# A change to a kernel

A Trainium2 kernel in raw Bass for eight cores. Each change is traced through the code before it is run; then its result is given, and at the end why.

## The inputs

From the reference program:

~~~python
kernel_name = 'mk_macaron_d1_jaxref_4096_70c49c'
~~~

The reference program's inputs, by name, type and shape, before any split over the cores:

~~~text
L0_attn_x: float32 [2, 4096, 4096]
L0_attn_Wq: float32 [4096, 4096]
L0_attn_Wk: float32 [128, 4096]
L0_attn_Wv: float32 [128, 4096]
L0_attn_Wo: float32 [4096, 4096]
L0_ffn_W_base: float32 [4096, 4096]
L0_ffn_b_base: float32 [4096]
L0_ffn_W_router: float32 [8, 4096]
L0_ffn_A: float32 [8, 16, 4096]
L0_ffn_B: float32 [8, 4096, 16]
~~~

## The kernel

This version passes the check below. Parts that the changes do not touch are left out, as marked.

~~~python
import numpy as np
import concourse.bass as bass
import concourse.mybir as mybir
from concourse.bass_utils import run_bass_kernel_spmd
from contextlib import ExitStack
F32 = mybir.dt.float32
BF16 = mybir.dt.bfloat16
AX = mybir.AxisListType
ALU = mybir.AluOpType
ACT = mybir.ActivationFunctionType
D = 4096
NC = 32
H = 32
DH = 128
OWN = 1024
EXT = 1536
NKC = EXT // 128
SCALE = 1.0 / float(np.sqrt(128.0))
EPS = 1e-5
AW = 56784
def resh(ap, shape):
    names = [chr(97 + i) for i in range(len(shape))]
    return ap.rearrange("p (" + " ".join(names) + ") -> p " + " ".join(names),
                        **{n: s for n, s in zip(names, shape)})
class Region:
    def __init__(self, t, off, words):
        self.t, self.off, self.end = t, off, off + words
    def f32(self, words, shape=None):
        o = self.off
        self.off += words
        assert self.off <= self.end, (self.off, self.end)
        ap = self.t[:, o:o + words]
        return resh(ap, shape) if shape else ap
    def bf16(self, n, shape=None):
        ap = self.f32((n + 1) // 2).bitcast(BF16)
        return resh(ap, shape) if shape else ap
    def sub(self, words):
        o = self.off
        self.off += words
        assert self.off <= self.end, (self.off, self.end)
        return Region(self.t, o, words)
    def again(self):
        return Region(self.t, self.off, self.end - self.off)
def program(T):
    nc = bass.Bass("TRN2", target_bir_lowering=False, dynamic_dma_scratch_size=2048)
    dt = lambda n, s, d=F32, k="ExternalInput": nc.dram_tensor(n, s, d, kind=k).ap()
    xp_h = dt("xp", [12, 128, D])
# ... lines 48 to 54 left out
    wr_h = dt("wr", [128, NC * 8])
    bs_h = dt("bs", [128, D])
    bb_h = dt("bb", [128, NC])
    cos_h = dt("cosx", [3, 128, 512])
    sin_h = dt("sinx", [3, 128, 512])
    a01_h = dt("a01", [128, 16])
    vm_h = dt("vm", [128, NKC])
    eye_h = dt("eye", [128, 128])
# ... lines 63 to 66 left out
    E = ctx.enter_context
    arena = E(nc.sbuf_tensor("arena", [128, AW], F32))
    PS = E(nc.psum_tensor("PS", [128, 4096], F32))
# ... lines 70 to 73 left out
    cst = root.sub(1488)
    XCR = [root.sub(8192) for _ in range(3)]
    OR = root.sub(16384)
    WR = [root.sub(2048) for _ in range(3)]
    SGR = root.sub(4096)
    KVR = root.sub(4096)
    xc = [r.again().bf16(NC * 512, (NC, 512)) for r in XCR]
    wring = [r.bf16(NC * 128, (NC, 128)) for r in WR]
    stg_r = SGR.again()
    stg = [stg_r.f32(2048) for _ in range(2)]
# ... lines 84 to 89 left out
    bh = cst.f32(NC)
    vmf = cst.f32(NKC)
    vmb = cst.bf16(NKC)
    a01 = cst.f32(16)
    eyef = cst.f32(128)
    rst = cst.f32(NC * 8)
# ... lines 96 to 116 left out
    f1 = dict(ar=f_ar, acc1=o1.f32(1536), acc2=o1.f32(1536))
# ... lines 118 to 131 left out
    OT = OR.again().bf16(2 * H * 512, (2, H, 512))
# ... lines 133 to 137 left out
    f2.update(acc1=kv2.f32(1024), acc2=kv2.f32(1024), sqs=[kv2.f32(512) for _ in range(2)],
              rh=kv2.f32(1024))
    FF = {"f1": f1, "wo": f2, "f2": f2}
    kvr = KVR.again()
    krb = kvr.bf16(EXT)
    vext = kvr.bf16(NKC * 130, (NKC, 130))
    tab = [[kvr.f32(512) for _ in range(2)] for _ in range(2)]
    tab = {0: tab[0], 1: tab[1], 2: tabh}
    att = XCR[2].again()
    sgb = [att.bf16(3072) for _ in range(2)]
    rt1 = [att.f32(512) for _ in range(2)]
    rt2 = [att.f32(512) for _ in range(2)]
    qrb = [att.bf16(512) for _ in range(2)]
    utm = [att.f32(128) for _ in range(4)]
    obf = [att.bf16(128) for _ in range(8)]
    usm = [att.f32(8) for _ in range(2)]
    x2v = XCR[2].again().f32(8192)
    xbuf = [KVR.again().f32(4096), x2v[:, 0:4096], x2v[:, 4096:8192], SGR.again().f32(4096)]
    up0 = XCR[0].again().f32(8192)
    x2s = [up0[:, 4096 + k * 1024:4096 + (k + 1) * 1024] for k in range(4)]
    x2s += [x2v[:, k * 1024:(k + 1) * 1024] for k in range(8)]
    upo = OR.again().f32(8192)
    x2s += [upo[:, k * 1024:(k + 1) * 1024] for k in range(8)]
    xc3 = [xc[0], xc[2]]
    NAMES = ["cst", "setup", "cast", "rcopy", "pcopy", "hwcopy", "acczero",
             "moments", "sqrt", "normed", "turned", "mturn", "dmul", "hwt", "evac", "acc",
             "mlow", "mrcol", "mhwt", "mk", "mout", "mstat",
             "sq", "meanback", "varback", "ln", "rs1", "tables", "kvhalf", "krope", "vmul", "vdone",
             "mkv", "mvt", "c1v", "c1p", "mq", "rope", "qadd", "msc", "sig", "mav", "comb", "mtr", "ocopy",
             "c2v", "c2p"]
    NAMES += ["stg%d" % k for k in range(2)] + ["xa%d" % k for k in range(4)] + ["xb%d" % k for k in range(4)]
    NAMES += ["xs%d" % k for k in range(4)] + ["st%d" % k for k in range(4)]
    NAMES += ["rg%d" % k for k in range(8)] + ["ry%d" % k for k in range(20)] + ["cs%d" % k for k in range(2)]
    S = {n: E(nc.semaphore("s_" + n)) for n in NAMES}
    C = {n: 0 for n in NAMES}
    def up(name, key, by=1):
        C[name] += by
        T[name, key] = C[name]
        return S[name], by
    def at(name, key):
        return S[name], T.get((name, key), 1)
    TK, TV, TQ, TO, TF = 32, 33, 34, 66, 98
    halves = [(0, 0), (0, 1), (1, 0), (1, 1), ("wa", 0), ("wa", 1), (2, 0), (2, 1), ("bs", 0), ("bs", 1)]
    halves += [(k, hf) for k in range(3, TO + 7) for hf in range(2)] + [("wa2", 0), ("wa2", 1)]
    halves += [(TO + 7, 0), (TO + 7, 1), ("bs2", 0), ("bs2", 1)]
    halves += [(k, hf) for k in range(TO + 8, TF + 32) for hf in range(2)]
    HALF = {key: m for m, key in enumerate(halves)}
    def half_src(key):
        k, hf = key
        cols = slice(hf * 2048, (hf + 1) * 2048)
        if k in ("wa", "wa2"):
            return wa_h[:, cols]
        if k in ("bs", "bs2"):
            return bs_h[:, cols]
        if k < TK:
            return wb_h[k][:, cols]
        if k == TK:
            return wk_h[:, cols]
        if k == TV:
            return wv_h[:, cols]
        if k < TO:
            return wq_h[k - TQ][:, cols]
        if k < TF:
            return wo_h[k - TO][:, cols]
        return wb_h[k - TF][:, cols]
    def half_dst(key):
        k, hf = key
        ch = slice(hf * 16, (hf + 1) * 16)
        if k == "wa":
            return f1["ar"][:, ch, 0:128]
        if k == "wa2":
            return f2["ar"][:, ch, 0:128]
        if k == "bs":
            return resh(f1["bb"], (NC, 128))[:, ch, :]
        if k == "bs2":
            return resh(f2["bb"], (NC, 128))[:, ch, :]
        return wring[k % 3][:, ch, :]
# ... lines 215 to 222 left out
    EV = [("f1",) + p for p in order1] + [("wo",) + p for p in ordero] + [("f2",) + p for p in order2]
    EN = {key: n for n, key in enumerate(EV)}
    MM = [("f1",) + p for p in order1] + [("wo",) + p for p in ordero] + [("f2",) + p for p in prods2]
    MN = {key: n for n, key in enumerate(MM)}
    def bank_of(key):
        base = {"f1": 0, "wo": 96, "f2": 96}[key[0]]
        return (MN[key] - base) % 4
    def before_in_bank(key):
        n = MN[key] - 4
        return MM[n] if n >= 0 and (key[0] != "wo" or n >= 96) else None
    tile_last = {}
    for of in range(32):
        tile_last[of] = ("mk", ("f1", of, 2 if of < 29 else 1))
        tile_last[TO + of] = ("mout", ("wo", of, 1))
        tile_last[TF + of] = ("mk", ("f2", of, 1))
    tile_last[TK] = ("mkv", (1, 0))
    tile_last[TV] = ("mkv", (1, 1))
    for h in range(H):
        tile_last[TQ + h] = ("mq", 2 * h + 1)
    xslot = [0, 1, 2, 0, 1, 2, 0, 1, 2, 0, 3, 0]
    x1_seq = [(t, c) for t in (2, 0, 1) for c in range(0, NC, 2)]
    x1_slot = [n % 8 if n < 32 else n % 4 for n in range(48)]
    x1_after, nx = [], 8
    for n in range(48):
        x1_after.append([])
        while nx < 48 and nx - (8 if nx < 36 else 4) <= n:
            x1_after[n].append(nx)
            nx += 1
    x1_of = {}
    for n, (t, c) in enumerate(x1_seq):
        x1_of[(t, c)] = x1_of[(t, c + 1)] = n
    c1 = lambda n: "c1p" if n % 4 == 3 else "c1v"
    MB = {2: (6, 4), 0: (7, 5), 1: (6, 4)}
    x2_seq = [(t, c) for t in range(2) for c in range(0, NC, 2)]
    x2_slot = [n if n < 12 else 12 + (n - 12) % 8 for n in range(32)]
    x2_after, nx = [], 20
    for n in range(32):
# ... lines 260 to 268 left out
    NU = 2 * H
    SC_AT = [13, 15, 18, 23, 26, 29]
    SB = [(2,), (3,), (4,), (5,), (0, 1), (6, 7)]
    AV_AT = {0: 0, 4: 1, 16: 2, 21: 3}
    kv_bank = {2: (0, 1), 0: (2, 3), 1: (4, 5)}
    def ext_slot(e):
        return 8 + e if e < 2 else (e - 2 if e < 10 else e)
    def s_col(j, p):
        if 2 <= j <= 5:
            return (j - 2) * 512 + p * 128
        if j < 2:
            return 2048 + j * 256 + p * 128
        return 2560 + (j - 6) * 256 + (p - 2) * 128
    def sc_bank(u, k):
        return 2 + (6 * u + k) % 3
    def sync(sy):
        sy.dma_start(out=eyef, in_=eye_h).then_inc(*up("cst", 0, 16))
        sy.dma_start(out=bh, in_=bb_h).then_inc(*up("cst", 1, 16))
        sy.dma_start(out=vmf, in_=vm_h).then_inc(*up("cst", 2, 16))
        sy.dma_start(out=a01, in_=a01_h).then_inc(*up("cst", 3, 16))
        sy.dma_start(out=rst, in_=wr_h).then_inc(*up("cst", 4, 16))
        def half(*key):
            m = HALF[key]
            if m >= 2:
                sy.wait_ge(*at("cast", m - 2))
            if m in (10, 11):
                sy.wait_ge(*at("normed", 10))
            sy.dma_start(out=stg[m % 2], in_=half_src(key)).then_inc(*up("stg%d" % (m % 2), m, 16))
        def tile(k):
            half(k, 0)
            half(k, 1)
        def piece(i):
            k = xslot[i]
            if i == 10:
                sy.wait_ge(*at("cast", HALF[("bs", 1)]))
            earlier = [j for j in range(i) if xslot[j] == k]
            if earlier:
                sy.wait_ge(*at("normed", earlier[-1]))
            sy.dma_start(out=xbuf[k][:, 0:2048], in_=xp_h[i][:, 0:2048]).then_inc(*up("xa%d" % k, i, 16))
            sy.dma_start(out=xbuf[k][:, 2048:4096], in_=xp_h[i][:, 2048:4096]).then_inc(*up("xb%d" % k, i, 16))
        def residual(n):
            if n >= len(EV):
                return
            stage, of, t = EV[n]
            k = n % 4
            if stage == "wo" and n - 96 < 4:
                sy.wait_ge(*at("mq", NU - 1))
            elif n >= 4:
                sy.wait_ge(*at("st%d" % k, n - 4))
                before, before_of, _ = EV[n - 4]
                if before != "f2":
                    sy.wait_ge(*at("sq", n - 4))
                    if before_of < 29:
                        sy.wait_ge(*at("acc", ("a1", n - 4)))
            if stage == "f2":
                m = EN["wo", of, t]
                sy.wait_ge(*at("st%d" % (m % 4), m))
            src = {"f1": xr_h, "wo": x1h, "f2": x2h}[stage]
            sy.dma_start(out=FF[stage]["xs"][k], in_=src[t, of]).then_inc(*up("xs%d" % k, n, 16))
        def x1_load(n):
# ... lines 329 to 331 left out
            if earlier:
                sy.wait_ge(*at(c1(earlier[-1]), earlier[-1]))
            for of in (c, c + 1):
                m = EN["f1", of, t]
                sy.wait_ge(*at("st%d" % (m % 4), m))
            if n < 8:
                sy.wait_ge(*at("hwcopy", ("f1", 2)))
                sy.wait_ge(*at("mturn", (10, 3)))
                sy.wait_ge(*at("normed", 11))
            sy.dma_start(out=resh(ring4[k], (2, 512)), in_=x1h[t, c:c + 2].rearrange("c p n -> p c n")
                         ).then_inc(*up("rg%d" % k, n, 16))
        def x1_loads_behind(first, count):
            for n in range(first, first + count):
                for m in x1_after[n]:
                    x1_load(m)
        for i in range(4):
            piece(i)
        tile(0)
        tile(1)
        half("wa", 0)
        half("wa", 1)
        tile(2)
        for i in range(4, 8):
            piece(i)
        half("bs", 0)
        half("bs", 1)
        for n in range(4):
            residual(n)
        for i in range(8, 12):
            piece(i)
            if i > 8:
                residual(i - 5)
        for n in range(7, 10):
            residual(n)
        tile(3)
        for n in range(10, 13):
            residual(n)
        tile(4)
        tile(5)
        n = 13
        for of in range(3, 29):
            if of + 3 < 32:
                tile(of + 3)
            for t in range(3):
                residual(n)
                n += 1
                if of == 25:
                    for m in ((0, 1, 2, 3), (4, 5), (6, 7))[t]:
                        x1_load(m)
        def residual1(n):
            if n < 96:
                residual(n)
        tile(TK)
        residual1(91)
# ... lines 386 to 398 left out
        x1_loads_behind(26, 3)
        def table(t, j, earlier):
            sy.wait_ge(*at("mk", ("f1", 31, 1)))
            if earlier is not None:
                sy.wait_ge(*at("tables", (earlier, 1)))
            sy.dma_start(out=csr[2 * j], in_=cos_h[t]).then_inc(*up("cs%d" % j, (t, 0), 16))
            sy.dma_start(out=csr[2 * j + 1], in_=sin_h[t]).then_inc(*up("cs%d" % j, (t, 1), 16))
# ... lines 406 to 438 left out
        def x2_loads_behind(first, count):
            for n in range(first, first + count):
                for m in x2_after[n]:
                    x2_load(m)
        def residualo(n):
            if n < 160:
                residual(n)
        n = 101
        for of in range(1, 29):
# ... lines 448 to 489 left out
        for n in range(164, 167):
            residual(n)
        tile(TF + 5)
        for n in range(167, 171):
            residual(n)
        n = 171
        for of in range(3, 32):
            if of > 3 and of + 3 < 32:
                tile(TF + of + 3)
            for t in range(2):
                if (of, t) != (3, 0):
                    residual(n)
                    n += 1
            if of == 3:
                tile(TF + 6)
    def gpsimd(q):
        q.wait_ge(*at("acczero", "f1"))
        q.drain()
        last_sum = {}
        def store(stage, of, t, sums=True):
            n = EN[stage, of, t]
            f = FF[stage]
            xs = f["xs"][n % 4]
            dst = {"f1": x1h, "wo": x2h, "f2": out_h}[stage]
            q.wait_ge(*at("evac", n))
            q.dma_start(out=dst[t, of], in_=xs).then_inc(*up("st%d" % (n % 4), n, 16))
            if sums:
                a1 = f["acc1"][:, tk(t)]
                a2 = f["acc2"][:, tk(t)]
                if (stage, t) in last_sum:
                    q.wait_ge(*at("acc", ("a2", last_sum[stage, t])))
                q.tensor_tensor(a1, a1, xs, ALU.add).then_inc(*up("acc", ("a1", n)))
                q.wait_ge(*at("sq", n))
                q.tensor_tensor(a2, a2, f["sqs"][n % 2], ALU.add).then_inc(*up("acc", ("a2", n)))
                last_sum[stage, t] = n
# ... lines 525 to 527 left out
        for of in range(3, 29):
            for t in range(3):
                store("f1", of, t)
        def center1(first, count):
            for n in range(first, first + count):
                if n % 4 == 3:
                    t, c = x1_seq[n]
                    q.wait_ge(*at("rg%d" % x1_slot[n], n))
                    q.wait_ge(*at("meanback", ("f1", t)))
                    q.wait_ge(*at("mk", ("f1", 31, t)))
                    q.tensor_tensor(xc[t][:, c:c + 2, :], resh(ring4[x1_slot[n]], (2, 512)),
                                    f1["acc1"][:, tk(t)].unsqueeze(1).broadcast_to([128, 2, 512]),
                                    ALU.subtract).then_inc(*up("c1p", n))
# ... lines 541 to 556 left out
        for u in range(NU):
# ... lines 558 to 560 left out
            q.tensor_tensor(qrb[u % 2], rt1[u % 2], rt2[u % 2], ALU.add).then_inc(*up("qadd", u))
        q.wait_ge(*at("acczero", "wo"))
        q.drain()
        store("wo", 0, 0)
        store("wo", 0, 1)
        for of in range(1, 29):
# ... lines 567 to 593 left out
        for of, t in order2:
# ... lines 595 to 597 left out
    def scalar(a):
        def cast(*key, parts=1, behind=None):
            m = HALF[key]
            k, hf = key
            if behind is not None:
                a.wait_ge(*behind)
            a.wait_ge(*at("stg%d" % (m % 2), m))
            if not isinstance(k, str) and k >= 3 and hf == 0:
                a.wait_ge(*at(*tile_last[k - 3]))
            src, dst = resh(stg[m % 2], (16, 128)), half_dst(key)
            n = 16 // parts
            for j in range(parts - 1):
                a.activation(dst[:, j * n:(j + 1) * n, :], src[:, j * n:(j + 1) * n, :], ACT.Copy)
            a.activation(dst[:, 16 - n:16, :], src[:, 16 - n:16, :], ACT.Copy).then_inc(*up("cast", m))
        def tile(k, parts=1):
            cast(k, 0, parts=parts)
            cast(k, 1, parts=parts)
        def deviation(i):
            a.wait_ge(*at("moments", i))
            a.activation(std[i % 2], meanvar[i % 2][:, 1:2], ACT.Sqrt, bias=eps4, scale=4.0).then_inc(*up("sqrt", i))
        def turned(i):
            t, p = i // 4, i % 4
            for g in range(4):
                a.wait_ge(*at("mturn", (i, g)))
                a.activation(xc[t][:, 8 * g:8 * g + 8, p * 128:(p + 1) * 128],
                             resh(bankh(6 + g % 2)[:, 0:1024], (8, 128)), ACT.Copy).then_inc(*up("turned", (i, g)))
        def gate(stage, t):
            if stage == "f2":
                a.wait_ge(*at("mrcol", t))
                if t > 0:
                    a.wait_ge(*at("hwt", (stage, t - 1)))
                a.activation(rcol, bank(6)[:, 0:4], ACT.Copy).then_inc(*up("rcopy", t))
            a.wait_ge(*at("dmul", (stage, t)))
            a.activation(p1, dm, ACT.Sigmoid, scale=2.0)
            a.activation(p2, dm, ACT.Sigmoid, scale=-2.0).then_inc(*up("pcopy", (stage, t)))
        def hwcopy(stage, t):
            a.wait_ge(*at("mhwt", (stage, t)))
            a.activation(FF[stage]["hw"][:, tk(t)], bankh(4)[:, 0:512], ACT.Copy).then_inc(*up("hwcopy", (stage, t)))
        def sq(stage, of, t):
            n = EN[stage, of, t]
            f = FF[stage]
            a.wait_ge(*at("evac", n))
            if stage == "wo" and n - 96 < 2:
                a.wait_ge(*at("acczero", "wo"))
            elif n >= 2:
                a.wait_ge(*at("acc", ("a2", n - 2)))
            a.activation(f["sqs"][n % 2], f["xs"][n % 4], ACT.Square).then_inc(*up("sq", n))
        def late(stage, of, t):
            n = EN[stage, of, t]
            f = FF[stage]
            s = f["sqs"][n % 2].bitcast(BF16)
            a.wait_ge(*at("evac", n))
            ps, po, pt = EV[n - 2]
            if po < 29:
                a.wait_ge(*at("acc", ("a2", n - 2)))
            else:
                a.wait_ge(*at("mstat", (ps, pt, po - 29)))
            a.activation(s[:, 0:512], f["xs"][n % 4], ACT.Copy)
            a.activation(s[:, 512:1024], f["xs"][n % 4], ACT.Square).then_inc(*up("sq", n))
        def stat(stage, t, mb):
            f = FF[stage]
            a.wait_ge(*at("mstat", (stage, t, 2)))
            a.activation(f["acc1"][:, tk(t)], bank(mb), ACT.Copy)
            a.activation(f["acc2"][:, tk(t)], bank(mb), ACT.Square).then_inc(*up("meanback", (stage, t)))
        for i in range(3):
            deviation(i)
            turned(i)
        cast(0, 0)
        deviation(3)
        turned(3)
        cast(0, 1)
        tile(1)
        a.wait_ge(*at("cst", 4))
        a.activation(f1["ar"][:, :, 128:136], resh(rst, (NC, 8)), ACT.Copy)
        cast("wa", 0)
        cast("wa", 1)
        tile(2)
        gate("f1", 0)
        hwcopy("f1", 0)
        for i in range(4, 8):
            deviation(i)
            turned(i)
        cast("bs", 0)
        cast("bs", 1)
        for of in range(3):
            sq("f1", of, 0)
        deviation(8)
        gate("f1", 1)
        hwcopy("f1", 1)
        for of in range(3):
            deviation(9 + of)
            turned(8 + of)
            sq("f1", of, 1)
        turned(11)
        tile(3)
        gate("f1", 2)
        hwcopy("f1", 2)
        for of in range(3):
            sq("f1", of, 2)
        tile(4)
        for of in range(3, 29):
            tile(of + 2)
            for t in range(3):
# ... lines 701 to 716 left out
        def rs1(t):
            a2 = f1["acc2"][:, tk(t)]
            a.wait_ge(*at("varback", ("f1", t)))
            a.activation(a2, a2, ACT.Ln, bias=eps1, scale=1.0).then_inc(*up("ln", ("f1", t)))
            a.wait_ge(*at("ln", ("f1", t)))
            a.activation(a2, a2, ACT.Exp, scale=-0.5).then_inc(*up("rs1", t))
# ... lines 723 to 727 left out
        def ocopy(u):
            a.wait_ge(*at("mtr", u))
            if u == 0:
                a.wait_ge(*at("vdone", 1))
                for of, t in ((31, 0), (31, 2), (31, 1), (30, 1), (29, 1)):
                    n = EN["f1", of, t]
                    a.wait_ge(*at("st%d" % (n % 4), n))
                a.wait_ge(*at("c1p", 47))
            a.activation(OT[:, u % 2, u // 2, :], bankh(7)[:, 0:512], ACT.Copy).then_inc(*up("ocopy", u))
        def sigmoid(u, k):
            a.wait_ge(*at("msc", (u, k)))
            if u >= 2:
                a.wait_ge(*at("mav", (u - 2, 3)))
            a.activation(sgb[u % 2][:, k * 512:(k + 1) * 512], bank(sc_bank(u, k)), ACT.Sigmoid,
                         scale=SCALE).then_inc(*up("sig", (u, k)))
# ... lines 743 to 755 left out
        for of in range(1, 29):
# ... lines 757 to 781 left out
        def rs2(t):
            rh = f2["rh"][:, tk(t)]
            a.wait_ge(*at("varback", ("wo", t)))
            a.activation(rh, f2["acc2"][:, tk(t)], ACT.Ln, bias=eps4, scale=4.0).then_inc(*up("ln", ("wo", t)))
            a.wait_ge(*at("ln", ("wo", t)))
            a.activation(rh, rh, ACT.Exp, scale=-0.5).then_inc(*up("rs1", ("wo", t)))
# ... lines 788 to 796 left out
        for of in range(3, 30):
# ... lines 798 to 801 left out
    def vector(v):
        v.memset(onesb, 1.0 / D)
        v.memset(onesf, 1.0 / D)
        v.memset(one1, 1.0)
        v.memset(eps1, EPS)
        v.memset(eps4, 4.0 * EPS)
        v.wait_ge(*at("cst", 4))
        v.tensor_copy(idb, eyef).then_inc(*up("setup", 1))
        v.tensor_copy(vmb, vmf)
        v.drain()
        v.tensor_scalar(bh, bh, 0.5, None, ALU.mult)
        v.memset(f1["acc1"], 0.0)
        v.memset(f1["acc2"], 0.0).then_inc(*up("acczero", "f1"))
        def normalise(i):
            j, k = i % 2, xslot[i]
            x = xbuf[k]
            for g in range(8):
                if g == 0:
                    v.wait_ge(*at("xa%d" % k, i))
                if g == 4:
                    v.wait_ge(*at("xb%d" % k, i))
                v.bn_stats(stats[j][:, g, :], x[:, g * 512:(g + 1) * 512])
            v.drain()
            v.bn_aggr(meanvar[j], stats[j]).then_inc(*up("moments", i))
            v.wait_ge(*at("sqrt", i))
            v.reciprocal(rstd[j], std[j])
            v.drain()
            if i >= 2:
                v.wait_ge(*at("mturn", (i - 2, 3)))
            v.tensor_scalar(xnt[j], x, meanvar[j][:, 0:1], rstd[j], ALU.subtract,
                            ALU.mult).then_inc(*up("normed", i))
        arv = resh(PS[:, 4 * 512:6 * 512], (4, 256))
        b8 = lambda x: x.unsqueeze(2).broadcast_to([128, 4, 8])
        def gating(stage, t):
            v.wait_ge(*at("mlow", (stage, t, 3)))
            v.tensor_copy(ltm, arv[:, :, 128:136])
            v.drain()
            v.reduce_max(m1, ltm, axis=AX.X)
            v.drain()
            v.tensor_tensor(eq1, ltm, b8(m1), ALU.is_equal)
            v.drain()
            v.scalar_tensor_tensor(msk, eq1, -1e30, ltm, ALU.mult, ALU.add)
            v.drain()
            v.reduce_max(m2, msk, axis=AX.X)
            v.drain()
            v.tensor_tensor(eq2, msk, b8(m2), ALU.is_equal)
            if stage == "f1":
                v.tensor_tensor(dm, m1, m2, ALU.subtract).then_inc(*up("dmul", (stage, t)))
            else:
                v.tensor_tensor(dm, m1, m2, ALU.subtract)
                v.drain()
                v.wait_ge(*at("rcopy", t))
                v.tensor_tensor(dm, dm, rcol, ALU.mult).then_inc(*up("dmul", (stage, t)))
            v.wait_ge(*at("pcopy", (stage, t)))
            v.scalar_tensor_tensor(eq1, eq1, 2.0, b8(p1), ALU.mult, ALU.mult)
            v.scalar_tensor_tensor(eq2, eq2, 2.0, b8(p2), ALU.mult, ALU.mult)
            v.drain()
            v.tensor_tensor(eq1, eq1, eq2, ALU.add)
            v.drain()
            h4 = resh(hwt, (4, 8, 16))
            if (stage, t) != ("f1", 0):
                v.wait_ge(*at("mhwt", (stage, t - 1) if t > 0 else ("f1", 2)))
            for p in range(3):
                v.tensor_tensor(h4[:, p], resh(arv[:, p, 0:128], (8, 16)),
                                eq1[:, p, :].unsqueeze(2).broadcast_to([128, 8, 16]), ALU.mult)
            v.tensor_tensor(h4[:, 3], resh(arv[:, 3, 0:128], (8, 16)),
                            eq1[:, 3, :].unsqueeze(2).broadcast_to([128, 8, 16]),
                            ALU.mult).then_inc(*up("hwt", (stage, t)))
        def evac(stage, of, t):
            key = (stage, of, t)
            n = EN[key]
            f = FF[stage]
            xs = f["xs"][n % 4]
            b = bank(bank_of(key))
            v.wait_ge(*at("mout", key))
            v.wait_ge(*at("xs%d" % (n % 4), n))
            if stage == "wo":
                v.tensor_tensor(xs, b, xs, ALU.add).then_inc(*up("evac", n))
            elif stage == "f1":
                v.scalar_tensor_tensor(xs, b, bh[:, of:of + 1], xs, ALU.add, ALU.add).then_inc(*up("evac", n))
            else:
                if of == 0:
                    v.wait_ge(*at("rs1", ("wo", t)))
                v.tensor_tensor(b, b, f["rh"][:, tk(t)], ALU.mult)
                v.drain()
                v.scalar_tensor_tensor(xs, b, bh[:, of:of + 1], xs, ALU.add, ALU.add).then_inc(*up("evac", n))
        def varback(stage, t, sb):
            a2 = FF[stage]["acc2"][:, tk(t)]
            v.wait_ge(*at("meanback", (stage, t)))
            v.tensor_tensor(a2, bank(sb), a2, ALU.subtract).then_inc(*up("varback", (stage, t)))
        for i in range(4):
            normalise(i)
        gating("f1", 0)
        for i in range(4, 8):
            normalise(i)
        for of in range(3):
            evac("f1", of, 0)
        normalise(8)
        gating("f1", 1)
        for of in range(3):
            normalise(9 + of)
            evac("f1", of, 1)
        gating("f1", 2)
        for of in range(3):
            evac("f1", of, 2)
        for of in range(3, 29):
            for t in range(3):
                evac("f1", of, t)
        def center1(first, count):
            for n in range(first, first + count):
                if n % 4 != 3:
                    t, c = x1_seq[n]
                    v.wait_ge(*at("rg%d" % x1_slot[n], n))
                    if n % 16 == 0:
                        v.wait_ge(*at("meanback", ("f1", t)))
                        v.wait_ge(*at("mk", ("f1", 31, t)))
                    v.tensor_tensor(xc[t][:, c:c + 2, :], resh(ring4[x1_slot[n]], (2, 512)),
                                    bank(MB[t][0]).unsqueeze(1).broadcast_to([128, 2, 512]),
                                    ALU.subtract).then_inc(*up("c1v", n))
# ... lines 921 to 937 left out
        def tables(t, j):
            a2 = f1["acc2"][:, tk(t)]
            v.wait_ge(*at("cs%d" % j, (t, 1)))
            v.wait_ge(*at("rs1", t))
            v.tensor_tensor(tab[t][0], csr[2 * j], a2, ALU.mult)
            v.tensor_tensor(tab[t][1], csr[2 * j + 1], a2, ALU.mult).then_inc(*up("tables", (t, 1)))
            v.drain()
        def rotate(src, tb, r1, r2):
            v.tensor_tensor(r1, src, tb[0], ALU.mult)
            v.tensor_tensor(r2[0:64], src[64:128], tb[1][0:64], ALU.mult)
            return v.tensor_tensor(r2[64:128], src[0:64], tb[1][64:128], ALU.mult)
        def keys(t):
            v.wait_ge(*at("mkv", (t, 0)))
            if t == 2:
                v.wait_ge(*at("c1v", 30))
                v.wait_ge(*at("c1p", 31))
            rotate(bank(kv_bank[t][0]), tab[t], f1["tmp"][0], f1["tmp"][1]).then_inc(*up("kvhalf", (t, 0)))
            v.drain()
            v.tensor_tensor(krb[:, tk(t)], f1["tmp"][0], f1["tmp"][1], ALU.add).then_inc(*up("krope", t))
        def values(t):
            j = t % 2
            v.wait_ge(*at("mkv", (t, 1)))
            if t == 2:
                v.wait_ge(*at("mstat", ("f1", 1, 2)))
            if t == 0:
                v.wait_ge(*at("mvt", 2))
            v.tensor_tensor(vTb[j], bank(kv_bank[t][1]), f1["acc2"][:, tk(t)],
                            ALU.mult).then_inc(*up("vmul", t))
        def values_back(t):
            sl = slice(t * 4, t * 4 + 4)
            v.wait_ge(*at("mvt", t))
            v.tensor_tensor(vext[:, sl, 0:128], resh(bankh(7)[:, 0:512], (4, 128)),
                            vmb[:, sl].unsqueeze(2).broadcast_to([128, 4, 128]), ALU.mult)
            v.tensor_copy(vext[:, sl, 128:129], vmb[:, sl].unsqueeze(2)).then_inc(*up("vdone", t))
# ... lines 972 to 991 left out
        def rope(u):
            j = u % 2
            v.wait_ge(*at("mq", u))
            if u >= 2:
                v.wait_ge(*at("qadd", u - 2))
            rotate(bank(j), tab[j], rt1[j], rt2[j]).then_inc(*up("rope", u))
        def combine(u, p):
            U = bank(5 + p % 2)
# ... lines 1000 to 1003 left out
            Q = (u % 2) * 4 + p
# ... lines 1005 to 1029 left out
        v.memset(f2["acc1"], 0.0)
        v.memset(f2["acc2"], 0.0).then_inc(*up("acczero", "wo"))
        for of, t in ordero[:58]:
            evac("wo", of, t)
# ... lines 1034 to 1063 left out
        for of in range(3):
            evac("f2", of, 0)
        gating("f2", 1)
        for of, t in order2[3:]:
            evac("f2", of, t)
    def tensor(t_):
        pe = t_
        def weights(k, c):
            if c == 0:
                pe.wait_ge(*at("cast", HALF[(k, 0)]))
            if c == 16:
                pe.wait_ge(*at("cast", HALF[(k, 1)]))
        def turn(i):
            x = xnt[i % 2]
            if i == 0:
                pe.wait_ge(*at("setup", 1))
            pe.wait_ge(*at("normed", i))
            for g in range(4):
                b = bankh(6 + g % 2)
                if g >= 2:
                    pe.wait_ge(*at("turned", (i, g - 2)))
                elif i > 0:
                    pe.wait_ge(*at("turned", (i - 1, g + 2)))
                for c in range(7):
                    pe.transpose(b[:, c * 128:(c + 1) * 128], x[:, (8 * g + c) * 128:(8 * g + c + 1) * 128], idb)
                pe.transpose(b[:, 896:1024], x[:, (8 * g + 7) * 128:(8 * g + 8) * 128],
                             idb).then_inc(*up("mturn", (i, g)))
        def lowrank(stage, xct, t, p):
# ... lines 1092 to 1095 left out
            if stage == "f1":
                pe.wait_ge(*at("turned", (4 * t + p, 3)))
                if t == 0 and p == 0:
                    pe.wait_ge(*at("cast", HALF[("wa", 1)]))
                if t > 0 and p == 0:
                    pe.wait_ge(*at("hwcopy", ("f1", t - 1)))
                if t > 0 and p == 2:
                    pe.wait_ge(*at("hwt", ("f1", t - 1)))
            else:
                if t == 0 and p == 0:
                    pe.wait_ge(*at("cast", HALF[("bs2", 1)]))
                    pe.wait_ge(*at("varback", ("wo", 0)))
                if t == 0 and p == 2:
                    pe.wait_ge(*at("varback", ("wo", 1)))
                if t == 1 and p == 0:
                    pe.wait_ge(*at("hwcopy", ("f2", 0)))
            for c in range(NC - 1):
                pe.matmul(dst, xct[:, c, cols], ar[:, c, :], start=(c == 0), stop=False)
            pe.matmul(dst, xct[:, 31, cols], ar[:, 31, :], start=False, stop=True).then_inc(*up("mlow", (stage, t, p)))
        def rcolumn(t):
            rh = f2["rh"][:, tk(t)]
            pe.wait_ge(*at("rs1", ("wo", t)))
            if t == 1:
                pe.wait_ge(*at("rcopy", 0))
            for p in range(3):
                pe.matmul(bank(6)[:, p:p + 1], rh[0:1, p * 128:(p + 1) * 128], one1[0:1, 0:1], start=True, stop=True)
            pe.matmul(bank(6)[:, 3:4], rh[0:1, 384:512], one1[0:1, 0:1], start=True,
                      stop=True).then_inc(*up("mrcol", t))
        def gtrans(stage, t):
            pe.wait_ge(*at("hwt", (stage, t)))
            for p in range(3):
                pe.transpose(bankh(4)[:, p * 128:(p + 1) * 128], hwt[:, p * 128:(p + 1) * 128], idb)
            pe.transpose(bankh(4)[:, 384:512], hwt[:, 384:512], idb).then_inc(*up("mhwt", (stage, t)))
        def products(key, xct, k, between=None, stop=False, last=True):
            w = wring[k % 3]
            b = bank(bank_of(key))
            prior = before_in_bank(key)
            if prior is not None:
                pe.wait_ge(*at("evac", EN[prior]))
            for c in range(NC):
                weights(k, c)
                mm = pe.matmul(b, w[:, c, :], xct[:, c, :], start=(c == 0), stop=(stop and c == NC - 1))
                if c == NC - 1:
                    mm.then_inc(*up("mout" if stop else "mk", key))
                if between is not None:
                    between(c)
        def bias(key):
            stage, of, t = key
            f = FF[stage]
            if of < 3:
                pe.wait_ge(*at("hwcopy", (stage, t)))
            pe.matmul(bank(bank_of(key)), f["bb"][:, of * 128:(of + 1) * 128], f["hw"][:, tk(t)], start=False,
                      stop=True).then_inc(*up("mout", key))
        def stat(stage, t, n, mb, sb):
            f = FF[stage]
            if n == 0:
                last = EN[stage, 28, t]
                pe.wait_ge(*at("acc", ("a2", last)))
                pe.matmul(bank(mb), onesf, f["acc1"][:, tk(t)], start=True, stop=False)
                pe.matmul(bank(sb), onesf, f["acc2"][:, tk(t)], start=True, stop=False)
            m = EN[stage, 29 + n, t]
            s = f["sqs"][m % 2].bitcast(BF16)
            pe.wait_ge(*at("sq", m))
            pe.matmul(bank(mb), onesb, s[:, 0:512], start=False, stop=(n == 2))
            pe.matmul(bank(sb), onesb, s[:, 512:1024], start=False,
                      stop=(n == 2)).then_inc(*up("mstat", (stage, t, n)))
        def lowranks(t):
            for p in range(4):
                lowrank("f1", xc[t], t, p)
        for i in range(4):
            turn(i)
        pe.wait_ge(*at("turned", (3, 3)))
        products(("f1", 0, 0), xc[0], 0)
        products(("f1", 1, 0), xc[0], 1)
        lowranks(0)
        products(("f1", 2, 0), xc[0], 2)
        gtrans("f1", 0)
        for i in range(4, 8):
            turn(i)
        lowranks(1)
        pe.wait_ge(*at("cast", HALF[("bs", 1)]))
        for of in range(3):
            bias(("f1", of, 0))
        products(("f1", 0, 1), xc[1], 0)
        gtrans("f1", 1)
        bias(("f1", 0, 1))
        turn(8)
        for of in (1, 2):
            products(("f1", of, 1), xc[1], of)
            bias(("f1", of, 1))
            turn(8 + of)
        turn(11)
        lowranks(2)
        products(("f1", 0, 2), xc[2], 0)
        gtrans("f1", 2)
        bias(("f1", 0, 2))
        for of in (1, 2):
            products(("f1", of, 2), xc[2], of)
            bias(("f1", of, 2))
        for of in range(3, 29):
            for t in range(3):
                products(("f1", of, t), xc[t], of)
                bias(("f1", of, t))
        def stat1(t, n):
            def between(c):
                if c == 18:
                    if n == 0 and t == 2:
                        pe.wait_ge(*at("turned", (11, 3)))
                        pe.wait_ge(*at("hwcopy", ("f1", 2)))
                        pe.wait_ge(*at("hwt", ("f1", 2)))
                    stat("f1", t, n, *MB[t])
            return between
        def stat11(c):
            if c == 18:
                pe.wait_ge(*at("c1v", 14))
                pe.wait_ge(*at("varback", ("f1", 2)))
                stat("f1", 1, 0, *MB[1])
        def group1(of, t, between=None):
            products(("f1", of, t), xc[t], of, between)
            bias(("f1", of, t))
# ... lines 1216 to 1248 left out
        def vtrans(t):
            pe.wait_ge(*at("vmul", t))
            if t == 2:
                pe.wait_ge(*at("c1v", 30))
                pe.wait_ge(*at("c1p", 31))
            if t == 0:
                pe.wait_ge(*at("vdone", 2))
            if t == 1:
                pe.wait_ge(*at("vdone", 0))
            for p in range(3):
                pe.transpose(bankh(7)[:, p * 128:(p + 1) * 128], vTb[t % 2][:, p * 128:(p + 1) * 128], idb)
            pe.transpose(bankh(7)[:, 384:512], vTb[t % 2][:, 384:512], idb).then_inc(*up("mvt", t))
        def stat12(c):
            if c == 10:
                stat("f1", 1, 1, *MB[1])
            if c == 18:
                stat("f1", 1, 2, *MB[1])
# ... lines 1266 to 1270 left out
        def queries(u, between=None):
# ... lines 1272 to 1275 left out
            else:
                pe.wait_ge(*at(*(("kvhalf", (2, 0)) if u == 0 else ("vmul", 2))))
            for c in range(NC):
                if h == 0 and c % 2 == 0:
# ... lines 1280 to 1287 left out
        def score(u, k):
# ... lines 1289 to 1295 left out
            else:
                pe.wait_ge(*at("sig", (u, k - 3) if k >= 3 else (u - 1, k + 3)))
            for i, j in enumerate(js):
                s = ext_slot(4 * (u % 2) + j)
# ... lines 1300 to 1318 left out
        def otrans(u):
            pe.wait_ge(*at("comb", (u, 3)))
            if u > 0:
                pe.wait_ge(*at("ocopy", u - 1))
            for p in range(3):
                pe.transpose(bankh(7)[:, p * 128:(p + 1) * 128], obf[(u % 2) * 4 + p], idb)
            pe.transpose(bankh(7)[:, 384:512], obf[(u % 2) * 4 + 3], idb).then_inc(*up("mtr", u))
        def attend(u):
            def between(c):
                if u >= 1 and c in AV_AT:
                    weigh(u - 1, AV_AT[c])
                if u >= 2 and c == 2:
                    otrans(u - 2)
                if u < NU and c in SC_AT:
                    score(u, SC_AT.index(c))
            return between
# ... lines 1335 to 1341 left out
        def first(t, u, between):
            pe.wait_ge(*at("ocopy", u - 3))
            pe.wait_ge(*at("rope", u - 2 if t == 1 else u - 1))
            w = wring[TO % 3]
            for c in range(31):
                weights(TO, c)
                pe.matmul(bank(t), w[:, c, :], OT[:, t, c, :], start=(c == 0), stop=False)
                between(c)
        def last_head(t):
            pe.wait_ge(*at("ocopy", NU - 2 + t))
            pe.matmul(bank(t), wring[TO % 3][:, 31, :], OT[:, t, 31, :], start=False,
                      stop=True).then_inc(*up("mout", ("wo", 0, t)))
# ... lines 1354 to 1357 left out
        def stat2(t, n):
            def between(c):
                if c == 18:
                    if n == 0 and t == 0:
                        pe.wait_ge(*at("sig", (NU - 1, 5)))
                        pe.wait_ge(*at("comb", (NU - 1, 3)))
                    stat("wo", t, n, *MB2[t])
            return between
        for of in range(1, 29):
# ... lines 1367 to 1378 left out
        def centred(t, between=None):
            def run(c):
                if between is not None:
                    between(c)
                if c % 2 == 1 and c < 31:
                    n = x2_of[(t, c + 1)]
                    pe.wait_ge(*at(c2(n), n))
            pe.wait_ge(*at(c2(16 * t), 16 * t))
            return run
        def group2(of, t, between=None):
            products(("f2", of, t), xc3[t], TF + of, between)
# ... lines 1390 to 1397 left out
        for of in range(3):
# ... lines 1399 to 1407 left out
        for of in range(3):
            bias(("f2", of, 1))
        for of in range(3, 32):
# ... lines 1411 to 1421 left out
def build():
    T = {}
    program(T)[1].close()
    known = dict(T)
    made = program(T)
    assert known == T
    return made
def _rope_tables(pos):
    inv = 1.0 / (10000.0 ** (np.arange(0, DH, 2, dtype=np.float32) / np.float32(DH)))
    f = np.outer(pos.astype(np.float32), inv)
    cos = np.zeros((len(pos), DH), dtype=np.float32)
    sin = np.zeros((len(pos), DH), dtype=np.float32)
    cos[:, 0::2] = np.cos(f); cos[:, 1::2] = np.cos(f)
    sin[:, 0::2] = np.sin(f); sin[:, 1::2] = np.sin(f)
    return cos, sin
def _tiles(w):
    o, i = w.shape
    return np.ascontiguousarray(
        w.reshape(o // 128, 128, i // 128, 128).transpose(0, 3, 2, 1)).reshape(o // 128, 128, i)
def kernel(L0_attn_x, L0_attn_Wq, L0_attn_Wk, L0_attn_Wv, L0_attn_Wo,
           L0_ffn_W_base, L0_ffn_b_base, L0_ffn_W_router, L0_ffn_A, L0_ffn_B):
    x = np.asarray(L0_attn_x, np.float32)
    B, S, _ = x.shape
# ... lines 1445 to 1452 left out
        wa=_tiles(f(L0_ffn_A).reshape(128, D))[0],
        wr=np.ascontiguousarray(wr.reshape(8, NC, 128).transpose(2, 1, 0)).reshape(128, NC * 8),
        bs=np.ascontiguousarray(np.transpose(f(L0_ffn_B), (0, 2, 1)).reshape(128, D)),
# ... lines 1456 to 1504 left out
~~~

## The check

Each version is built for the chip and then run in the instruction-level simulator with its race detector on. The run must end, and the outputs must be finite and agree with the reference within bounds. A version can fail by a data race, a semaphore race, a deadlock, NaN or inf, wrong values, a read of memory that it has not written, or a refusal by the build. The simulator fills memory that was never written with NaN and refuses most reads of bytes that still belong to an earlier tile. The race detector takes semaphore waits and drains, with what follows from them, as order. Queue order serves between TensorE's matmuls and transposes, except in the row-tile case below; on another engine it does not order a compute instruction's write after an earlier compute instruction's read, whatever the distance. It also counts as data races, when nothing orders them, two engines on one PSUM bank and 32-partition quadrant, reads included; two matmuls from different row tiles of one tiling mode into one bank and quadrant; and two Pool instructions in which different Q7 cores both read or both write the same 16 partitions, the cores being counted from each operand's start partition. A wait on an engine's compute instruction covers its earlier compute instructions. Most reads of SBUF or PSUM bytes last written under another tensor's name are refused, padding included.

## Change 1, to the kernel above

~~~diff
--- before.py
+++ after.py
@@ -152,7 +152,9 @@
     obf = [att.bf16(128) for _ in range(8)]
     usm = [att.f32(8) for _ in range(2)]
     x2v = XCR[2].again().f32(8192)
-    xbuf = [KVR.again().f32(4096), x2v[:, 0:4096], x2v[:, 4096:8192], SGR.again().f32(4096)]
+    x1v = XCR[1].again().f32(8192)
+    xbuf = [KVR.again().f32(4096), x2v[:, 0:4096], x2v[:, 4096:8192], SGR.again().f32(4096),
+            x1v[:, 0:4096], x1v[:, 4096:8192]]
     up0 = XCR[0].again().f32(8192)
     x2s = [up0[:, 4096 + k * 1024:4096 + (k + 1) * 1024] for k in range(4)]
     x2s += [x2v[:, k * 1024:(k + 1) * 1024] for k in range(8)]
@@ -165,9 +167,10 @@
              "sq", "meanback", "varback", "ln", "rs1", "tables", "kvhalf", "krope", "vmul", "vdone",
              "mkv", "mvt", "c1v", "c1p", "mq", "rope", "qadd", "msc", "sig", "mav", "comb", "mtr", "ocopy",
              "c2v", "c2p"]
-    NAMES += ["stg%d" % k for k in range(2)] + ["xa%d" % k for k in range(4)] + ["xb%d" % k for k in range(4)]
+    NAMES += ["stg%d" % k for k in range(2)] + ["xa%d" % k for k in range(6)] + ["xb%d" % k for k in range(6)]
     NAMES += ["xs%d" % k for k in range(4)] + ["st%d" % k for k in range(4)]
     NAMES += ["rg%d" % k for k in range(8)] + ["ry%d" % k for k in range(20)] + ["cs%d" % k for k in range(2)]
+    NAMES += ["ya%d" % k for k in range(4)] + ["yb%d" % k for k in range(4)]
     S = {n: E(nc.semaphore("s_" + n)) for n in NAMES}
     C = {n: 0 for n in NAMES}
     def up(name, key, by=1):
@@ -177,7 +180,7 @@
     def at(name, key):
         return S[name], T.get((name, key), 1)
     TK, TV, TQ, TO, TF = 32, 33, 34, 66, 98
-    halves = [(0, 0), (0, 1), (1, 0), (1, 1), ("wa", 0), ("wa", 1), (2, 0), (2, 1), ("bs", 0), ("bs", 1)]
+    halves = [(0, 0), (0, 1), (1, 0), (1, 1), (2, 0), (2, 1), ("wa", 0), ("wa", 1), ("bs", 0), ("bs", 1)]
     halves += [(k, hf) for k in range(3, TO + 7) for hf in range(2)] + [("wa2", 0), ("wa2", 1)]
     halves += [(TO + 7, 0), (TO + 7, 1), ("bs2", 0), ("bs2", 1)]
     halves += [(k, hf) for k in range(TO + 8, TF + 32) for hf in range(2)]
@@ -239,7 +242,7 @@
     tile_last[TV] = ("mkv", (1, 1))
     for h in range(H):
         tile_last[TQ + h] = ("mq", 2 * h + 1)
-    xslot = [0, 1, 2, 0, 1, 2, 0, 1, 2, 0, 3, 0]
+    xslot = [4, 5, 1, 2, 0, 1, 2, 0, 1, 2, 0, 3]
     x1_seq = [(t, c) for t in (2, 0, 1) for c in range(0, NC, 2)]
     x1_slot = [n % 8 if n < 32 else n % 4 for n in range(48)]
     x1_after, nx = [], 8
@@ -282,28 +285,18 @@
     def sc_bank(u, k):
         return 2 + (6 * u + k) % 3
     def sync(sy):
-        sy.dma_start(out=eyef, in_=eye_h).then_inc(*up("cst", 0, 16))
-        sy.dma_start(out=bh, in_=bb_h).then_inc(*up("cst", 1, 16))
-        sy.dma_start(out=vmf, in_=vm_h).then_inc(*up("cst", 2, 16))
-        sy.dma_start(out=a01, in_=a01_h).then_inc(*up("cst", 3, 16))
-        sy.dma_start(out=rst, in_=wr_h).then_inc(*up("cst", 4, 16))
         def half(*key):
             m = HALF[key]
             if m >= 2:
                 sy.wait_ge(*at("cast", m - 2))
             if m in (10, 11):
-                sy.wait_ge(*at("normed", 10))
+                sy.wait_ge(*at("normed", 11))
             sy.dma_start(out=stg[m % 2], in_=half_src(key)).then_inc(*up("stg%d" % (m % 2), m, 16))
         def tile(k):
             half(k, 0)
             half(k, 1)
         def piece(i):
             k = xslot[i]
-            if i == 10:
-                sy.wait_ge(*at("cast", HALF[("bs", 1)]))
-            earlier = [j for j in range(i) if xslot[j] == k]
-            if earlier:
-                sy.wait_ge(*at("normed", earlier[-1]))
             sy.dma_start(out=xbuf[k][:, 0:2048], in_=xp_h[i][:, 0:2048]).then_inc(*up("xa%d" % k, i, 16))
             sy.dma_start(out=xbuf[k][:, 2048:4096], in_=xp_h[i][:, 2048:4096]).then_inc(*up("xb%d" % k, i, 16))
         def residual(n):
@@ -348,23 +341,17 @@
             piece(i)
         tile(0)
         tile(1)
+        tile(2)
         half("wa", 0)
         half("wa", 1)
-        tile(2)
-        for i in range(4, 8):
-            piece(i)
         half("bs", 0)
         half("bs", 1)
         for n in range(4):
             residual(n)
-        for i in range(8, 12):
-            piece(i)
-            if i > 8:
-                residual(i - 5)
-        for n in range(7, 10):
+        for n in range(4, 7):
             residual(n)
         tile(3)
-        for n in range(10, 13):
+        for n in range(7, 13):
             residual(n)
         tile(4)
         tile(5)
@@ -503,8 +490,19 @@
             if of == 3:
                 tile(TF + 6)
     def gpsimd(q):
+        for i in range(4, 12):
+            k = xslot[i]
+            earlier = [j for j in range(i) if xslot[j] == k]
+            if earlier:
+                q.wait_ge(*at("normed", earlier[-1]))
+            if i == 11:
+                q.wait_ge(*at("cast", HALF[("bs", 1)]))
+            q.dma_start(out=xbuf[k][:, 0:2048], in_=xp_h[i][:, 0:2048]).then_inc(*up("ya%d" % k, i, 16))
+            q.dma_start(out=xbuf[k][:, 2048:4096], in_=xp_h[i][:, 2048:4096]).then_inc(*up("yb%d" % k, i, 16))
+            if i == 4:
+                q.memset(f1["acc1"], 0.0)
+                q.memset(f1["acc2"], 0.0).then_inc(*up("acczero", "f1"))
         q.wait_ge(*at("acczero", "f1"))
-        q.drain()
         last_sum = {}
         def store(stage, of, t, sums=True):
             n = EN[stage, of, t]
@@ -659,35 +657,55 @@
             a.wait_ge(*at("mstat", (stage, t, 2)))
             a.activation(f["acc1"][:, tk(t)], bank(mb), ACT.Copy)
             a.activation(f["acc2"][:, tk(t)], bank(mb), ACT.Square).then_inc(*up("meanback", (stage, t)))
-        for i in range(3):
-            deviation(i)
-            turned(i)
+        a.dma_start(out=eyef, in_=eye_h).then_inc(*up("cst", 0, 16))
+        a.dma_start(out=bh, in_=bb_h).then_inc(*up("cst", 1, 16))
+        a.dma_start(out=vmf, in_=vm_h).then_inc(*up("cst", 2, 16))
+        a.dma_start(out=a01, in_=a01_h).then_inc(*up("cst", 3, 16))
+        a.dma_start(out=rst, in_=wr_h).then_inc(*up("cst", 4, 16))
+        deviation(0)
+        turned(0)
+        deviation(1)
+        turned(1)
         cast(0, 0)
+        deviation(2)
+        turned(2)
+        cast(0, 1)
         deviation(3)
+        cast(1, 0)
         turned(3)
-        cast(0, 1)
-        tile(1)
+        cast(1, 1)
+        deviation(4)
+        cast(2, 0)
+        deviation(5)
+        turned(4)
+        cast(2, 1)
         a.wait_ge(*at("cst", 4))
         a.activation(f1["ar"][:, :, 128:136], resh(rst, (NC, 8)), ACT.Copy)
+        deviation(6)
+        turned(5)
         cast("wa", 0)
         cast("wa", 1)
-        tile(2)
+        deviation(7)
+        turned(6)
+        cast("bs", 0)
+        cast("bs", 1)
+        deviation(8)
+        turned(7)
+        deviation(9)
         gate("f1", 0)
         hwcopy("f1", 0)
-        for i in range(4, 8):
-            deviation(i)
-            turned(i)
-        cast("bs", 0)
-        cast("bs", 1)
         for of in range(3):
             sq("f1", of, 0)
-        deviation(8)
         gate("f1", 1)
         hwcopy("f1", 1)
+        deviation(10)
+        a.wait_ge(*at("normed", 9))
+        turned(8)
+        deviation(11)
+        turned(9)
         for of in range(3):
-            deviation(9 + of)
-            turned(8 + of)
             sq("f1", of, 1)
+        turned(10)
         turned(11)
         tile(3)
         gate("f1", 2)
@@ -810,16 +828,14 @@
         v.tensor_copy(vmb, vmf)
         v.drain()
         v.tensor_scalar(bh, bh, 0.5, None, ALU.mult)
-        v.memset(f1["acc1"], 0.0)
-        v.memset(f1["acc2"], 0.0).then_inc(*up("acczero", "f1"))
         def normalise(i):
             j, k = i % 2, xslot[i]
             x = xbuf[k]
             for g in range(8):
                 if g == 0:
-                    v.wait_ge(*at("xa%d" % k, i))
+                    v.wait_ge(*at(("xa%d" if i < 4 else "ya%d") % k, i))
                 if g == 4:
-                    v.wait_ge(*at("xb%d" % k, i))
+                    v.wait_ge(*at(("xb%d" if i < 4 else "yb%d") % k, i))
                 v.bn_stats(stats[j][:, g, :], x[:, g * 512:(g + 1) * 512])
             v.drain()
             v.bn_aggr(meanvar[j], stats[j]).then_inc(*up("moments", i))
@@ -889,17 +905,16 @@
             a2 = FF[stage]["acc2"][:, tk(t)]
             v.wait_ge(*at("meanback", (stage, t)))
             v.tensor_tensor(a2, bank(sb), a2, ALU.subtract).then_inc(*up("varback", (stage, t)))
-        for i in range(4):
+        for i in range(10):
             normalise(i)
-        gating("f1", 0)
-        for i in range(4, 8):
-            normalise(i)
+            if i == 8:
+                gating("f1", 0)
         for of in range(3):
             evac("f1", of, 0)
-        normalise(8)
         gating("f1", 1)
+        normalise(10)
+        normalise(11)
         for of in range(3):
-            normalise(9 + of)
             evac("f1", of, 1)
         gating("f1", 2)
         for of in range(3):
@@ -1166,24 +1181,28 @@
             turn(i)
         pe.wait_ge(*at("turned", (3, 3)))
         products(("f1", 0, 0), xc[0], 0)
+        turn(4)
         products(("f1", 1, 0), xc[0], 1)
+        turn(5)
+        products(("f1", 2, 0), xc[0], 2)
+        turn(6)
         lowranks(0)
-        products(("f1", 2, 0), xc[0], 2)
+        turn(7)
+        pe.wait_ge(*at("turned", (7, 3)))
+        products(("f1", 0, 1), xc[1], 0)
         gtrans("f1", 0)
-        for i in range(4, 8):
-            turn(i)
-        lowranks(1)
         pe.wait_ge(*at("cast", HALF[("bs", 1)]))
         for of in range(3):
             bias(("f1", of, 0))
-        products(("f1", 0, 1), xc[1], 0)
+        lowranks(1)
+        products(("f1", 1, 1), xc[1], 1)
         gtrans("f1", 1)
-        bias(("f1", 0, 1))
         turn(8)
-        for of in (1, 2):
-            products(("f1", of, 1), xc[1], of)
+        products(("f1", 2, 1), xc[1], 2)
+        turn(9)
+        for of in range(3):
             bias(("f1", of, 1))
-            turn(8 + of)
+        turn(10)
         turn(11)
         lowranks(2)
         products(("f1", 0, 2), xc[2], 0)
~~~

### Trace

1. Hunks in diff order.
   - `xbuf` gains slots 4 and 5, the two halves of XCR[1], which is also `xc[1]`.
   - Semaphores: `xa`/`xb` grow from 4 to 6 each, and `ya`/`yb` (4 each) are new.
   - `halves` puts tile 2 before "wa".
   - `xslot` becomes `[4, 5, 1, 2, 0, 1, 2, 0, 1, 2, 0, 3]`.
   - `sync` loses the five constant loads and the slot waits in `piece`. Halves 10 and 11 now wait on `normed` 11. Pieces 4 to 11 leave this queue.
   - `gpsimd` loads pieces 4 to 11, zeroes `f1["acc1"]` and `f1["acc2"]`, and drops its drain.
   - `scalar` issues the constant loads and gets a new order of `deviation`, `turned`, `cast`, `gate`, `sq`.
   - `vector` drops two memsets, waits on `ya`/`yb` for i >= 4, and runs `normalise` 0 to 9 with `gating("f1", 0)` after i == 8.
   - `tensor` interleaves `turn`, `products`, `lowranks`, `gtrans`, `bias` differently.

2. Semaphore total. The names printed before the change come to 47 + 2 + 8 + 8 + 30 = 95; the change adds 12, giving 107. The Trainium skill's overview gives 256 on the core, of which some are reserved, so this likely closes.

3. Does the slot move overwrite live data? Pieces 0 to 3 go to slots 4, 5, 1, 2, all first uses, so the removed wait in `piece` guarded nothing there. On `gpsimd`, piece 5 (slot 1) waits `normed` 2, piece 6 waits `normed` 3, 7 waits 4, 8 waits 5, 9 waits 6, and 10 waits 7. Piece 11 goes to slot 3 (SGR, the staging buffers) after `cast` of ("bs", 1), which covers the earlier casts. Halves 10 and 11 then wait `normed` 11. `turned(4)` writes `xc[1]` over pieces 0 and 1, but its `mturn` (4, g) comes after `normed` 4, hence after the reads of pieces 0 and 1. `turned(8)` writes `xc[2]` over slots 1 and 2, whose last piece is 9; the line `a.wait_ge(*at("normed", 9))` covers that.

4. Does the zeroing on Pool still precede its use? `acczero` for "f1" is 1, on the second memset; `q.wait_ge(*at("acczero", "f1"))` waits for it, and a wait on a compute instruction covers earlier compute instructions of that engine. The vector engine's "wo" increment makes 2, long after the `acc` chain has passed that wait. With the drain dropped, the semaphore orders the two memsets before their use.

5. Constant loads on the scalar queue: `cst` reaches 5 x 16 = 80, and both `v.wait_ge(*at("cst", 4))` and the scalar wait name 80. The full count covers all five transfers.

6. Do halves and casts agree? `sync` issues tile 0, 1, 2, "wa", "bs" as m = 0 to 9; scalar casts in the same order. Each half m >= 2 waits `cast` m-2, always an earlier cast.

7. Does the first part of the new order make progress? Piece 4 loads without a wait.
   - `deviation(4)` follows `turned(3)`, whose `mturn` (3, g) needs only `turn(3)`.
   - `turned(4)` needs `turn(4)`, placed after `products(("f1", 0, 0), ...)`, which needs `cast` of (0, 1), already done.
   - `normalise(6)` needs `mturn` (4, 3) and `sqrt` 6, and `deviation(6)` follows `turned(4)`.
   - `turned(5)` needs `turn(5)` after the product of tile 1, cast already.
   - `turned(6)` needs `turn(6)` after the product of tile 2, also cast.
   - `deviation(8)` needs `moments` 8, with piece 8 gated by `normed` 5.
   - `lowranks(0)` needs `turned` (3, 3) and the "wa" casts, both done. `turn(7)` follows it, so `turned(7)` completes.
   Everything up to `turned(7)` on scalar and `normalise(8)` on vector can finish.

8. What happens next on those two engines? Scalar's printed order is `turned(7)`, `deviation(9)`, `gate("f1", 0)`. Vector's is `normalise(8)`, `gating("f1", 0)`, `normalise(9)`. Is there a cycle?
   - `deviation(9)` begins with `a.wait_ge(*at("moments", 9))`. `moments` rises by one per piece from 1, so it waits for 10. The only increment to 10 is `v.bn_aggr(meanvar[j], stats[j]).then_inc(*up("moments", i))` in `normalise(9)`; after `normalise(8)` the value is 9.
   - `normalise(9)` stands behind `gating("f1", 0)`. That passes `mlow` ("f1", 0, 3), makes `dmul` 1, and then reaches `v.wait_ge(*at("pcopy", (stage, t)))`, with value 1.
   - The first `pcopy` increment is the second Sigmoid in `gate("f1", 0)`, on scalar, behind `deviation(9)`.
   Scalar waits for vector's `moments` 10 and vector waits for scalar's `pcopy` 1. The skill's PSUM page calls ScalarE and VectorE queues strict FIFO, so neither later instruction passes the blocked wait. No other printed line increments `moments` or `pcopy`.

9. Is this independent of timing? Both waits lie in straight-line code on one queue each. The two-pass `build` only fixes the wait values; in the second pass they are 10 and 1. PE halts as well: `gtrans("f1", 0)` waits on `hwt`, which is produced later in the same `gating`. Pool reaches `store`, waiting on `evac`, which never comes.

10. Remaining places. `products(("f1", 0, 1), ...)` is preceded by the added wait on `turned` (7, 3), so `xc[1]` is complete. `lowrank` for t = 1 waits `hwcopy` ("f1", 0) before reusing bank 4, and `hwt` before bank 5. The line that defines `order1` is left out; the visible evacuation order is in step with the new product order. The hidden line behind `dst` in `lowrank` does not bear on the cycle. No race shows in the printed prefix before the stop.

11. Weighing: the one fault found is the cycle of step 8, certain on every schedule and met before the first evacuation. The forecast is a run that stops with scalar at `moments` 10 and vector at `pcopy` 1.

Verdict before the run: it deadlocks (chance of passing: 2 in 100).

### Result

The version deadlocked.

~~~text
DeadlockException: Deadlock detected!
simulate(): machine quiescent with 5 timeline(s) still parked — deadlock:
  Core 0: DVE waits for ACT, ACT waits for DVE.
  Core 0: DVE is stuck at I-6012 (EventSemaphore, just before kernel.py:872): s_pcopy (Sem104) is 0 and must be >= 1. ACT I-3259 (Activation, kernel.py:630) would add 1, but comes 4 instructions after I-3255, where ACT is stuck; 4 more instructions would add to it.
  Core 0: ACT is stuck at I-3255 (EventSemaphore, just before kernel.py:615): s_moments (Sem107) is 9 and must be >= 10. DVE I-6033 (BNStatsAggregate, kernel.py:841) would add 1, but comes 21 instructions after I-6012, where DVE is stuck; 2 more instructions would add to it.
  Core 0: PE is stuck at I-11449 (EventSemaphore, just before kernel.py:1142): s_hwt (Sem113) is 0 and must be >= 1. DVE I-6021 (TensorTensor, kernel.py:883) would add 1, but comes 9 instructions after I-6012, where DVE is stuck; 4 more instructions would add to it.
  Core 0: PL is stuck at I-1833 (EventSemaphore, just before kernel.py:513): s_evac (Sem114) is 0 and must be >= 1. DVE I-6041 (TensorScalarPtr, kernel.py:897) would add 1, but comes 29 instructions after I-6012, where DVE is stuck; 223 more instructions would add to it.
  Core 0: SP is stuck at I-76 (EventSemaphore, just before kernel.py:320): s_st0 (Sem165) is 0 and must be >= 16. PL I-1834 (DMACopy, kernel.py:513) would add 16, but comes 1 instruction after I-1833, where PL is stuck; 55 more instructions would add to it.
~~~

## Trying a fix

Step 8 found it: ACT parks in `deviation(9)` on s_moments 9 of 10, DVE in `gating("f1", 0)` on s_pcopy 0 of 1. PE on s_hwt, Pool on s_evac and SP on s_st0 only follow. Placing `deviation(9)` behind `gate("f1", 0)` matches the order on DVE.

~~~diff
--- before.py
+++ after.py
@@ -692,6 +692,6 @@
         deviation(8)
         turned(7)
+        gate("f1", 0)
         deviation(9)
-        gate("f1", 0)
         hwcopy("f1", 0)
         for of in range(3):
~~~

`pcopy` now needs only `dmul`, so `gating` ends and `normalise(9)` meets `deviation(9)`. `hwcopy` follows, fed by `gtrans`. The later chain closes too: `gate("f1", 1)` precedes `deviation(10)`, `turned(8)` precedes `deviation(11)`, and `normed` 11 frees halves 10 and 11. No count or buffer changes. The remaining risk is a race or order fault past the old stop, where `order1`, early stores and some buffer placements are left out. Chance of passing: 83 in 100.

The patched version passed the check.

The run confirms the cause: the swapped order passes the whole check, with nothing further behind the cycle. It was not run on a chip. The patch cures the fault and adds no wait; all that it gives up is issuing `deviation(9)` ahead of the gate, a place that could never complete. The code shows another place, untested: `gating("f1", 0)` on vector after `normalise(9)`. The left-out lines that the forecast names as a risk brought no failure.

## Why change 1 failed

The rule that decides the case is in-order issue: the Trainium skill's PSUM page calls the ScalarE and VectorE queues strict FIFO, so a blocked wait holds everything behind it, including what the other engine needs.

The kernel before the change had the same waits, but its `gate("f1", 0)` preceded `deviation(4)` and its `gating("f1", 0)` preceded `normalise(4)`, so the two orders agreed.

A chip would hang too (not run): the debugging page names unsatisfiable semaphore waits as a cause of hangs.

The trace in hindsight. The forecast was right, and by the real cause; step 8 decided it. Recounted and correct: 95 plus 12 semaphores in step 2, the slot waits of pieces 5 to 10 in step 3, 80 for `cst` in step 5.

The message confirms step 9 on PE and Pool, and step 7's claim that both engines get as far as step 8. The remark in step 10 that the evacuation order fits holds for the printed calls; that the numbers in `EN` and `MN` follow the same order rests on the left-out `order1`. Its "bank 4" and "bank 5" rest on the printed `arv` (banks 4 and 5, two values of `p` in each), which `gating` reads after `mlow`; the `dst` line itself is left out. The deadlocked run could not settle them; the patched version passed in the simulator with those lines unchanged.

To carry over. When a change reorders helper calls on two in-order engines that signal each other in both directions, write the two call orders side by side and check that each wait's producer does not stand, directly or through a third engine, behind a wait on the first engine's own later work.
